# A change to a kernel

A Trainium2 kernel in raw Bass. Each change is traced through the code before it is run; then its result is given, and at the end why.

## The inputs

From the reference program:

~~~python
kernel_name = 'mk_decoder_postln_d4_seqx_r8_480f0d'
~~~

The reference program's inputs, by name, type and shape:

~~~text
x: float32 [8, 256, 256]
ctx_2048: float32 [8, 64, 256]
mask_BxS2_bk0: bool [8, 64]
L0_attn_W_qkv: float32 [768, 256]
L0_attn_b_qkv: float32 [768]
L0_attn_W_out: float32 [256, 256]
L0_attn_b_out: float32 [256]
L0_xattn_Wq: float32 [256, 256]
L0_xattn_bq: float32 [256]
L0_xattn_Wkv: float32 [256, 512]
L0_xattn_bkv: float32 [512]
L0_xattn_Wp: float32 [256, 256]
L0_xattn_bp: float32 [256]
L0_ffn_w1: float32 [704, 256]
L0_ffn_w2: float32 [704, 256]
L0_ffn_w3: float32 [256, 704]
L1_attn_w_qkv: float32 [5120, 256]
L1_attn_w_o: float32 [256, 2048]
L1_attn_q_norm_w: float32 [128]
L1_attn_q_norm_b: float32 [128]
L1_attn_k_norm_w: float32 [128]
L1_attn_k_norm_b: float32 [128]
L1_xattn_wq: float32 [256, 256]
L1_xattn_bq: float32 [256]
L1_xattn_wkv: float32 [512, 256]
L1_xattn_bkv: float32 [512]
L1_xattn_wp: float32 [256, 256]
L1_xattn_bp: float32 [256]
L1_ffn_w1: float32 [1024, 256]
L1_ffn_g1: float32 [256]
L1_ffn_w2: float32 [1024, 256]
L1_ffn_g2: float32 [256]
L1_ffn_w3: float32 [256, 1024]
L1_ffn_g3: float32 [1024]
L2_attn_Wq: float32 [256, 256]
L2_attn_Wk: float32 [256, 256]
L2_attn_Wv: float32 [256, 256]
L2_attn_Wo: float32 [256, 256]
L2_attn_rms_w: float32 [256]
L2_xattn_Wq: float32 [256, 256]
L2_xattn_Wg: float32 [256, 256]
L2_xattn_bg: float32 [256]
L2_xattn_Wkv: float32 [512, 256]
L2_xattn_Wo: float32 [256, 256]
L2_ffn_gate_w: float32 [1024, 256]
L2_ffn_gate_b: float32 [1024]
L2_ffn_val_w: float32 [1024, 256]
L2_ffn_val_b: float32 [1024]
L2_ffn_out_w: float32 [256, 1024]
L2_ffn_out_b: float32 [256]
L3_attn_Wq: float32 [256, 4096]
L3_attn_Wk: float32 [256, 512]
L3_attn_Wv: float32 [256, 512]
L3_attn_Wo: float32 [4096, 256]
L3_attn_q_norm_w: float32 [128]
L3_attn_k_norm_w: float32 [128]
L3_ffn_w_gate: float32 [1024, 256]
L3_ffn_w_up: float32 [1024, 256]
L3_ffn_w_down: float32 [256, 1024]
~~~

## The kernel

This version passes the check below. Parts that the changes do not touch are left out, as marked.

~~~python
from contextlib import ExitStack
import numpy as np
import concourse.bass as bass
from concourse import mybir
P = 128
SEQS = 8
TOK = 256
TT = TOK // P
DM = 256
KC = DM // P
CTX = 64
HEADS = 16
DH = DM // HEADS
PAD = 32
PCH = HEADS * PAD // P
# ... lines 16 to 28 left out
AX = mybir.AxisListType
BLOBS = [
# ... lines 31 to 54 left out
class Views(dict):
    def __init__(self, tile, entries):
        at = 0
# ... lines 58 to 66 left out
class Counted:
    def __init__(self, eng, own):
        self.eng, self.own, self.count = eng, own, {}
    def __call__(self, ins, sem=None, free=False):
        sem = self.own if sem is None else sem
        ins.then_inc(sem, 1)
        self.count[id(sem)] = self.count.get(id(sem), 0) + 1
        if not free:
            self.eng.wait_ge(sem, self.count[id(sem)])
class Core:
    def __init__(self, nc, ctx):
# ... lines 78 to 81 left out
        self.X = self.sb("X", [P, (SEQS + 2) * TT, DM])
        self.const = self.sb("const", [P, width(CONSTS)])
        self.k = Views(self.const, CONSTS)
        self.idb = self.sb("idb", [P, P], BF16)
# ... lines 86 to 96 left out
        self.oT = self.sb("oT", [P, KC, TOK])
# ... lines 98 to 101 left out
        self.ps = ctx.enter_context(nc.psum_tensor("ps", [P, 8, 512], F32))
        self.loaded = [ctx.enter_context(nc.semaphore(f"loaded_{name}")) for name, _ in BLOBS]
    def sb(self, name, shape, dt=F32):
        return self.ctx.enter_context(self.nc.sbuf_tensor("s_" + name, shape, dt))
    def bank(self, n, dt=F32):
        b = self.ps[:, n, :]
        return b if dt is F32 else b.bitcast(dt)
class Sublayer:
    def __init__(self, core, n):
# ... lines 111 to 116 left out
        (self.x_copied, self.xT_made, self.xT_ready, self.y_made, self.var_ready, self.rstd_ready,
         self.vec_step, self.on_ready, self.oT_made, self.oT_ready, self.y_read) = self.sem(
# ... lines 119 to 124 left out
    def sb(self, name, shape, dt=F32):
        return self.ctx.enter_context(self.nc.sbuf_tensor(f"{self.tag}_{name}", shape, dt))
    def sem(self, *names):
        new = [self.ctx.enter_context(self.nc.semaphore(f"{self.tag}_{name}")) for name in names]
        self.sems += new
        return new
# ... lines 131 to 139 left out
    def pe_turn_x(self, pe, bank=0, t=0):
# ... lines 141 to 147 left out
    def act_xT(self, a, bank=0, t=0):
        c = self.core
        a.wait_ge(self.xT_made, t + 1)
        a.copy(c.XT[:], c.bank(bank).rearrange("p (k t) -> p k t", k=KC)).then_inc(self.xT_ready, 1)
# ... lines 152 to 162 left out
    def pe_project_on(self, pe, w, bank=1, t=0, tiles=range(TT)):
# ... lines 164 to 170 left out
    def act_oT(self, a, turn_bank=2, t=0):
        c = self.core
        a.wait_ge(self.oT_made, t + 1)
        a.copy(c.oT[:], c.bank(turn_bank).rearrange("p (k t) -> p k t", k=KC)).then_inc(self.oT_ready, 1)
    def vec_norm(self, v, i, bank, bias=None, apart=False):
# ... lines 176 to 198 left out
    def vec_norm_scale(self, v, at, t=0):
# ... lines 200 to 205 left out
    def vec_add_y(self, v, at, bank, bias, t=0):
# ... lines 207 to 248 left out
        last = pe.matmul(out, lhs(k), rhs(k), start=(k == 0), stop=(k == n - 1))
    return last
def causal_scores(pe, c, bank, q, k, K=slice(0, P)):
# ... lines 252 to 255 left out
        last = pe.matmul(out[:, j * P:(j + 1) * P], c.idb[:], c.causal[:], start=False, stop=True)
# ... lines 257 to 261 left out
def sublayer_l0_attn(core, n, prefetch):
    nc, c = core.nc, core
    PAIRS = HEADS // 2
    U = SEQS * PAIRS
# ... lines 266 to 281 left out
    with Sublayer(core, n) as S:
        w = S.w
        qT = S.sb("qT", [P, 2, 2, KC, TOK])
        kT = S.sb("kT", [P, 2, KC, TOK])
# ... lines 286 to 289 left out
        nmx = S.sb("negmax", [P, 4, TT, 2])
        ri = S.sb("rsums", [P, TT, HEADS])
        Xb = c.Xc
        (xb_ready, side_made, side_act, side_vec, scores_made, max_ready, exp_ready, turned, first_ready, second_ready,
         o_made, o_ready) = S.sem("xb_ready", "side_made", "side_act", "side_vec", "scores_made", "max_ready", "exp_ready",
# ... lines 295 to 300 left out
        def pe_side(pe, x):
            what, i = x
            m = number[x]
            if m:
                pe.wait_ge(side_act, act_through(steps[m - 1]))
                pe.wait_ge(side_vec, vec_through(steps[m - 1]))
# ... lines 307 to 310 left out
            elif what in ("Q", "K"):
                at = 0 if what == "Q" else KC
# ... lines 313 to 332 left out
            last.then_inc(side_made, 1)
        def act_side(a, x):
# ... lines 335 to 337 left out
            a.wait_ge(side_made, number[x] + 1)
# ... lines 339 to 345 left out
            last.then_inc(side_act, 1)
        def vec_side(v, x):
# ... lines 348 to 351 left out
            e.wait_ge(side_made, number[x] + 1)
# ... lines 353 to 370 left out
        with nc.Block() as block:
# ... lines 372 to 375 left out
            def _(pe):
                def scores(p):
                    i, m, ch, e = quad(p)
                    if p % PAIRS == 0:
                        pe.wait_ge(side_act, act_through(("K", i)))
                        pe.wait_ge(side_vec, vec_through(("Q", i)))
                    if p >= 2:
                        pe.wait_ge(exp_ready, p - 1)
# ... lines 384 to 392 left out
                    last.then_inc(scores_made, 1)
                def turn(p):
                    pe.wait_ge(exp_ready, p + 1)
                    if p:
                        pe.wait_ge(first_ready, p)
                        pe.wait_ge(second_ready, p)
                    for x in range(2):
                        last = turn_probs(pe, c.bank(4 + x), pr[:, p % 4, x, :], c.k["ident"])
                    last.then_inc(turned, 1)
                def values(q):
# ... lines 403 to 405 left out
                    if m == 0:
                        pe.wait_ge(side_vec, vec_through(("V", i)))
# ... lines 408 to 414 left out
                    last.then_inc(o_made, 1)
# ... lines 416 to 428 left out
            def _(a):
                def exps(p):
                    a.wait_ge(max_ready, p + 1)
                    if p >= 4:
                        a.wait_ge(turned, p - 3)
# ... lines 434 to 438 left out
                    last.then_inc(exp_ready, 1)
                def take_first(p):
                    a.wait_ge(turned, p + 1)
                    if p >= 4:
                        a.wait_ge(o_made, p // 2 - 1)
                    a.copy(prT[:, p // 2 % 2, 2 * (p % 2), :], c.bank(4)[:, 0:3 * P]).then_inc(first_ready, 1)
                def take_out(q):
                    a.wait_ge(o_made, q + 1)
                    a.copy(OT[:, q // 4 % 2, q % 4, :], c.bank(6)[:, 0:TOK]).then_inc(o_ready, 1)
# ... lines 448 to 460 left out
            def _(eng):
                v = Counted(eng, S.vec_step)
                def maxima(p):
                    eng.wait_ge(scores_made, p + 1)
                    s = c.ps[:, 2 * (p % 2):2 * (p % 2) + 2, :]
                    v(eng.tensor_reduce(nmx[:, p % 4, 0, :], s[:, :, 0:P], AX.X, ALU.max, negate=True), free=True)
                    v(eng.tensor_reduce(nmx[:, p % 4, 1, :], s[:, :, P:3 * P], AX.X, ALU.max, negate=True), max_ready, free=True)
                def take_second(p):
                    eng.wait_ge(turned, p + 1)
                    if p >= 4:
                        eng.wait_ge(o_made, p // 2 - 1)
# ... lines 472 to 474 left out
                for b in range(2):
                    for j in range(TT):
                        v(eng.memset(heads_of(V[:, b, j, :])[:, :, DH:DH + 1], 1.0), free=True)
                for x in steps[:4]:
                    vec_side(v, x)
                for s in SLOTS:
# ... lines 481 to 486 left out
                    i = s // PAIRS - 1
                    if s % PAIRS == 7 and i >= 0:
                        S.vec_norm_scale(v, i + 1, i)
            @block.gpsimd
            def _(g):
                g.wait_ge(S.loaded, 16)
                for i in range(SEQS):
                    if i:
                        g.wait_ge(side_vec, vec_through(("Y", i - 1)))
# ... lines 496 to 501 left out
def quantize_heads(v, x, am, sc, inv, tmp):
    e = v.eng
    v(e.tensor_reduce(am, heads_of(x), AX.X, ALU.max, apply_absolute_value=True))
    v(e.tensor_scalar(sc, am, 1.0 / 127.0, 1e-8, ALU.mult, ALU.max))
    v(e.reciprocal(inv, sc))
    v(e.tensor_tensor(heads_of(tmp), heads_of(x), spread(inv, DH), ALU.mult))
    v(e.tensor_scalar(tmp, tmp, MAGIC, MAGIC, ALU.add, ALU.subtract))
def sublayer_l0_cross(core, n, prefetch):
    nc, c = core.nc, core
    KEYS = SEQS * CTX
    KT = KEYS // P
    ROWS = 4 * DH
    QCH = HEADS * ROWS // P
    PAIRS = TT * HEADS // 2
# ... lines 516 to 522 stand in the diff
    for s in SLOTS:
        if s % PAIRS in STEP_AT:
            what, ahead = STEP_AT[s % PAIRS]
            i = s // PAIRS + ahead
            if 0 <= i < SEQS:
                step_at[s] = (what, i)
                steps.append((what, i))
    number = {x: m for m, x in enumerate(steps)}
    BY_ACT, BY_VEC = ("X", "T0", "T1", "oT"), ("Q", "Y")
    def act_through(x):
# ... lines 533 to 548 stand in the diff
        ks = S.sb("kscale", [P, 2, HEADS])
        rq = S.sb("rq", [P, TT, HEADS * ROWS], BF16)
        kT = S.sb("kT", [P, QCH, KEYS], BF16)
        qT = S.sb("qT", [P, 2, QCH, TOK], BF16)
        vT = S.sb("vT", [P, KC, KEYS])
        V = S.sb("V", [P, KT, DM], BF16)
# ... lines 555 to 571 stand in the diff
        K_TURN_BANK = (6, 0, 6, 1)
        def parts(j):
            return rq[:, j, :].rearrange("p (h r d) -> p r h d", h=HEADS, r=4)
        def turn_rows(pe, bank, j):
            for ch in range(QCH):
                last = pe.transpose(c.bank(bank, BF16)[:, ch * P:(ch + 1) * P], rq[:, j, ch * P:(ch + 1) * P], c.idb[:])
            return last
        def rows_of(bank):
            return c.bank(bank, BF16).rearrange("p (c t) -> p c t", c=QCH)
        def place(p):
            b, r = p // PAIRS, p % PAIRS
            return b, r // (PAIRS // TT), r % (PAIRS // TT)
        def pe_side(pe, x):
            what, i = x
            m = number[x]
            if m:
                pe.wait_ge(side_act, act_through(steps[m - 1]))
                pe.wait_ge(side_vec, vec_through(steps[m - 1]))
# ... lines 590 to 596 left out
            elif what in ("T0", "T1"):
                j = int(what[1])
                pe.wait_ge(q_parts, TT * i + j + 1)
                last = turn_rows(pe, 7, j)
            elif what == "oT":
# ... lines 602 to 605 left out
            else:
                for j in range(TT):
                    last = project(pe, halves[:, j, :], lambda k: c.oT[:, k, j * P:(j + 1) * P], lambda k: w["wp"][:, k, :])
            last.then_inc(side_made, 1)
        def act_side(a, x):
# ... lines 611 to 613 left out
            a.wait_ge(side_made, number[x] + 1)
            if what == "X":
                last = a.copy(c.XT[:], halves)
            elif what == "oT":
                last = a.copy(c.oT[:], halves)
            else:
                j = int(what[1])
                last = a.copy(qT[:, i % 2, :, j * P:(j + 1) * P], rows_of(7))
            last.then_inc(side_act, 1)
        def vec_side(v, x):
# ... lines 624 to 627 left out
            e.wait_ge(side_made, number[x] + 1)
            if what == "Q":
                if i:
                    e.wait_ge(q_parts, TT * i)
                v(e.tensor_tensor(row[:], halves, over(w["bq"], TT), ALU.add), side_vec)
                v(e.tensor_reduce(am[:], heads_of(flat(row[:]), 2 * HEADS), AX.X, ALU.max, apply_absolute_value=True))
                v(e.tensor_scalar(qs[:, i % 2, :], am[:], DH ** -0.5 / 127.0, 1e-8, ALU.mult, ALU.max))
                v(e.reciprocal(inv[:], qs[:, i % 2, :]))
                v(e.tensor_scalar(inv[:], inv[:], DH ** -0.5, None, ALU.mult), q_scaled)
            else:
                e.wait_ge(xb_ready, i + 1)
                v(e.tensor_tensor(c.R[:], Xb[:], halves, ALU.add), side_vec)
                S.vec_norm_stats(v)
        def pool_q(p, i):
            g = p.eng
            g.wait_ge(q_scaled, i + 1)
            if i:
                g.wait_ge(side_made, number["T1", i - 1] + 1)
            else:
                g.wait_ge(k_turned, KT)
            p(g.tensor_tensor(heads_of(flat(tmp[:]), 2 * HEADS), heads_of(flat(row[:]), 2 * HEADS), spread(inv[:], DH), ALU.mult))
            p(g.tensor_scalar(tmp[:], tmp[:], MAGIC, MAGIC, ALU.add, ALU.subtract))
            for j in range(TT):
                for part in range(3):
                    p(g.tensor_copy(parts(j)[:, part], heads_of(tmp[:, j, :])), q_parts if part == 2 else None, free=True)
        with nc.Block() as block:
# ... lines 654 to 659 stand in the diff
                    b, j, m = place(p)
                    if p == 0:
                        pe.wait_ge(kT_ready, KT)
# ... lines 663 to 698 stand in the diff
                for t in range(KT):
                    project(pe, c.bank(t)[:, 0:DM], lambda k: ctxT[:, k, t * P:(t + 1) * P],
                            lambda k: w["wk"][:, k, :]).then_inc(k_made, 1)
                for f in range(KC):
                    project(pe, c.bank(4 + f), lambda k: w["wv"][:, k, f * P:(f + 1) * P],
                            lambda k: ctxT[:, k, :]).then_inc(v_made, 1)
                for x in steps[:2]:
                    pe_side(pe, x)
                for t in range(KT):
# ... lines 708 to 712 left out
                pe.wait_ge(k_rows, KT)
                for t in range(KT):
                    for f in range(KC):
                        last = pe.transpose(c.bank(2 + t // 2)[:, (t % 2) * DM + f * P:(t % 2) * DM + (f + 1) * P],
                                            vT[:, f, t * P:(t + 1) * P], c.k["ident"])
                    if t % 2:
                        last.then_inc(v_turned, 1)
                for x in steps[2:4]:
                    pe_side(pe, x)
# ... lines 722 to 729 stand in the diff
                        values(s - VALUE_LAG)
            @block.scalar
            def _(a):
                def exps(p):
                    b, j, m = place(p)
                    a.wait_ge(max_ready, p + 1)
                    if p >= 3:
# ... lines 737 to 750 stand in the diff
                    a.activation(vT[:, f, :], c.bank(4 + f), ACT.Identity, bias=w["bv"][:, f:f + 1]).then_inc(vT_ready, 1)
                act_side(a, steps[0])
                for f in range(KC):
                    a.wait_ge(v_scaled, f + 1)
                    a.activation(vT[:, f, :], vT[:, f, :], ACT.Identity, bias=c.magic[:, 0:1], scale=vsc[:, f, 2:3]).then_inc(v_round, 1)
                for t in range(KT):
                    a.wait_ge(k_turned, t + 1)
                    a.copy(kT[:, :, t * P:(t + 1) * P], rows_of(K_TURN_BANK[t])).then_inc(kT_ready, 1)
                for x in steps[1:4]:
                    act_side(a, x)
# ... lines 761 to 768 stand in the diff
            def _(eng):
                v = Counted(eng, S.vec_step)
# ... lines 771 to 787 stand in the diff
                        eng.wait_ge(side_act, act_through(("oT", b - 1)))
                    v(eng.tensor_tensor(heads_of(flat(c.On[:]), 2 * HEADS), heads_of(c.bank(6), 2 * HEADS), spread(ri[:], DH), ALU.mult), o_read)
                    eng.sem_inc(S.on_ready, 1)
                eng.wait_ge(S.loaded, 16)
                for t in range(KT):
                    x = kx[:, t % 2, :]
                    eng.wait_ge(k_made, t + 1)
                    if t >= 2:
# ... lines 796 to 798 left out
                    v(eng.tensor_tensor(heads_of(x), heads_of(tmp[:, 0, :]), spread(ks[:, 0, :], DH), ALU.mult), k_rows)
                for f in range(KC):
                    eng.wait_ge(vT_ready, f + 1)
                    a_, s_, i_ = (vsc[:, f, x:x + 1] for x in range(3))
                    v(eng.tensor_reduce(a_, vT[:, f, :], AX.X, ALU.max, apply_absolute_value=True))
                    v(eng.tensor_scalar(s_, a_, 1.0 / 127.0, 1e-8, ALU.mult, ALU.max))
                    v(eng.reciprocal(i_, s_), v_scaled)
                vec_side(v, steps[1])
                for f in range(KC):
                    v(eng.tensor_scalar(w["wp"][:, f, :], w["wp"][:, f, :], vsc[:, f, 1:2], None, ALU.mult))
                for t in range(0, KT, 2):
                    eng.wait_ge(v_turned, t // 2 + 1)
                    v(eng.tensor_scalar(flat(V[:, t:t + 2, :]), c.bank(2 + t // 2), MAGIC, None, ALU.subtract), v_ready)
                    eng.sem_inc(v_ready, 1)
# ... lines 813 to 820 stand in the diff
                    if i >= 0 and s % PAIRS == VALUE_LAG - 1:
                        outputs(i)
                    if i >= 0 and s % PAIRS == 13:
                        S.vec_norm_scale(v, i + 1, i)
            @block.gpsimd
            def _(g):
                p = Counted(g, pool_step)
# ... lines 828 to 834 stand in the diff
                    x = kx[:, t % 2, :]
                    g.wait_ge(k_rows, t + 1)
                    if t >= 2:
                        g.wait_ge(k_turned, t - 1)
                    for part in range(3):
                        o = parts(t % 2)[:, part]
                        p(g.tensor_copy(o, heads_of(x)))
# ... lines 842 to 845 left out
                for s in SLOTS:
                    if 0 <= s - 1 < U:
                        steps_of(s - 1)
                    i = s // PAIRS
                    if s % PAIRS == 2 and i + 1 < SEQS:
                        pool_q(p, i + 1)
                    if i and s % PAIRS == 8:
                        if i > 1:
                            g.wait_ge(side_vec, vec_through(("Y", i - 2)))
                        g.tensor_tensor(Xb[:], c.X[:, i * TT:(i + 1) * TT, :], over(w["bp"], TT), ALU.add).then_inc(xb_ready, 1)
                    if i and s % PAIRS == 11:
                        S.pool_rstd(g, i - 1)
        S.clear()
def mean_abs(S, parts, count, tot, mean, junk):
    nc, c = S.nc, S.core
    M = len(parts)
    sums_ready, last_sum_ready, sums_made = S.sem("sums_ready", "last_sum_ready", "sums_made")
# ... lines 863 to 869 left out
    def vector(v):
        e = v.eng
        e.wait_ge(S.loaded, 16)
        for m, part in enumerate(parts[:-1]):
            v(e.tensor_reduce(tot[:, m:m + 1], part, AX.X, ALU.add, apply_absolute_value=True), sums_ready)
# ... lines 875 to 877 left out
def ternary_weights(S, parts, outs, scale, inv):
    c = S.core
    inv_ready, part_rounded = S.sem("inv_ready", "part_rounded")
    def scalar(a):
        a.wait_ge(inv_ready, 1)
        for m, part in enumerate(parts):
            if m:
                a.activation(part, part, ACT.Identity, bias=c.magic[:, 0:1], scale=inv[:, m:m + 1]).then_inc(part_rounded, 1)
    def vector(v):
        e = v.eng
        v(e.reciprocal(inv[:, 0:len(parts)], scale[:, 0:len(parts)]), inv_ready)
# ... lines 889 to 896 left out
def flat(ap):
    return ap.rearrange("p a b -> p (a b)")
def sublayer_l0_ffn(core, n, prefetch):
# ... lines 900 to 903 left out
    with Sublayer(core, n) as S:
# ... lines 905 to 908 left out
        gates_made, sig_ready, h_ready = S.sem("gates_made", "sig_ready", "h_ready")
        parts = [flat(w["w1"]), flat(w["w2"]), flat(w["w3"])]
        mean_pe, mean_act, mean_vec = mean_abs(S, parts, F704 * DM, tot, mean, flat(hT[:, 0])[:, 0:parts[2].shape[1]])
# ... lines 912 to 1018 left out
def sublayer_ternary_ffn(core, n, prefetch, kind):
# ... lines 1020 to 1027 left out
    with Sublayer(core, n) as S:
# ... lines 1029 to 1050 left out
        (tanh_ready, ln_ready, xi_ready, xi_turned, xiT_ready, xsum_ready, xmean_ready, xrr_ready,
         gu_made, pre_ready, silu_ready, gu_used, hsum_ready, hmean_ready, hrr_ready, u_ready, u_turned, uT_ready, had_made,
         hscale_ready, hround_ready, hi_ready, hi_turned, hiT_ready, y_tile) = S.sem(
# ... lines 1054 to 1060 left out
        with nc.Block() as block:
# ... lines 1062 to 1068 left out
            def _(a):
# ... lines 1070 to 1072 left out
                if norms:
                    a.wait_ge(tanh_ready, 1)
                    for m, part in enumerate(parts):
                        a.activation(part, part, ACT.Tanh, scale=inv[:, m:m + 1]).then_inc(tanh_ready, 1)
                    a.activation(lnp[:, 0:3], mean[:, 0:3], ACT.Ln, bias=c.ones[:, 0:1]).then_inc(ln_ready, 1)
                    a.activation(lnm[:, 0:3], mean[:, 0:3], ACT.Ln, bias=c.ones[:, 0:1], scale=-1.0).then_inc(ln_ready, 1)
# ... lines 1079 to 1095 left out
        def whole(v, out, scratch, sem, free=False):
            v(v.eng.tensor_scalar(out, scratch, MAGIC, levels - 1.0 if hadamard else levels, ALU.subtract, ALU.min), sem, free)
        def row(t):
            return c.X[:, TT + t, :]
        with nc.Block() as block:
# ... lines 1101 to 1161 left out
            def _(a):
# ... lines 1163 to 1166 left out
                def silu(t, hf):
# ... lines 1168 to 1171 left out
                    else:
# ... lines 1173 to 1175 left out
                        a.activation(gt[:, g % 2, :], c.bank(1 + 2 * (g % 2)), ACT.Silu,
                                     scale=f[:, t, 0:1]).then_inc(silu_ready, 1)
                if norms:
                    square_input(0)
                for s in range(NT + 3):
# ... lines 1181 to 1185 left out
                    if hadamard and 2 <= s < NT + 2:
                        a.wait_ge(u_turned, s - 1)
                        a.copy(flat(uT[:]), c.ps[:, 5:7, :].rearrange("p a b -> p (a b)")).then_inc(uT_ready, 1)
                    if s >= 3:
                        a.wait_ge(hi_turned, s - 2)
                        a.copy(hiT[:, (s - 3) % 2, :], c.bank(7, BF16)).then_inc(hiT_ready, 1)
# ... lines 1192 to 1204 left out
                    if 2 <= s < NT + 2:
# ... lines 1206 to 1210 left out
                        a.activation(qh[:], x, ACT.Identity, bias=c.magic[:, 0:1],
                                     scale=rc[:, s - 2, 2:3]).then_inc(hround_ready, 1)
# ... lines 1213 to 1344 left out
def sublayer_l1_cross(core, n, prefetch):
    nc, c = core.nc, core
    HC = HEADS // KC
    PAIRS = HEADS // 2
    VW = 2 * DH + 2
    U = TT * KC
    NS = SEQS
    with Sublayer(core, n) as S:
# ... lines 1353 to 1357 left out
        kT = S.sb("kT", [P, KC, SEQS + 1, CTX])
# ... lines 1359 to 1361 left out
        qT = S.sb("qT", [P, 2, KC, TOK])
        pr = S.sb("pr", [P, 2, HC * CTX])
        pT = S.sb("pT", [P, 2, HC * CTX])
# ... lines 1365 to 1368 left out
        (w_ready, w_turned, w_taken, ctx_ready, kv_made, xq_ready, q_made, q_ready, kd_ready, vd_ready, scores_made, diff_ready,
         exp_ready, turned, turned_ready, o_made, o_read) = S.sem(
            "w_ready", "w_turned", "w_taken", "ctx_ready", "kv_made", "xq_ready", "q_made", "q_ready", "kd_ready", "vd_ready",
            "scores_made", "diff_ready", "exp_ready", "turned", "turned_ready", "o_made", "o_read")
        def quantize_rows(v, out, x, sem):
# ... lines 1374 to 1379 left out
            for k in range(TT):
                v(e.tensor_scalar(out[:, k, :], tmp[:, k, :], MAGIC, sc[:, k:k + 1], ALU.subtract, ALU.mult), sem, free=k == 0)
# ... lines 1382 to 1399 left out
        def pool_keys_values(g, b, at):
# ... lines 1401 to 1403 left out
            g.tensor_copy(Vd[:, b].rearrange("p g c -> p (g c)"), Vall[:, at].rearrange("p g c -> p (g c)")).then_inc(vd_ready, 1)
        rows = [w["wq"][:, t:t + 1, :] for t in range(KC)] + [w["wp"][:, t:t + 1, :] for t in range(KC)]
        with nc.Block() as block:
# ... lines 1407 to 1459 left out
            def _(a):
                for t in range(len(rows)):
                    a.wait_ge(w_turned, t + 1)
                    out = (wqT if t < KC else wpT)[:, :, (t % KC) * P:(t % KC + 1) * P]
                    a.copy(out, c.bank(6 + t % 2)[:, 0:KC * P].rearrange("p (k t) -> p k t", k=KC)).then_inc(w_taken, 1)
# ... lines 1465 to 1475 left out
        with nc.Block() as block:
            @block.tensor
            def _(pe):
                def scores(u):
# ... lines 1480 to 1485 left out
                    pe.matmul(c.bank(4 + u % 2), qT[:, b % 2, ch, j * P:(j + 1) * P], kd[:, b % 2, ch].rearrange("p h m -> p (h m)"),
                              start=True, stop=True).then_inc(scores_made, 1)
                def turn(u):
                    pe.wait_ge(exp_ready, u + 1)
                    if u:
                        pe.wait_ge(turned_ready, u)
                    for g in range(4):
                        last = pe.transpose(c.bank(3)[:, g * P:(g + 1) * P], pr[:, u % 2, g * P:(g + 1) * P], c.k["ident"])
                    last.then_inc(turned, 1)
                def values(u):
                    b, j, ch = u // U, u // KC % TT, u % KC
                    pe.wait_ge(turned_ready, u + 1)
                    if b and u % U == 0:
                        pe.wait_ge(vd_ready, b)
                        pe.wait_ge(o_read, b)
# ... lines 1501 to 1504 left out
                    last.then_inc(o_made, 1)
# ... lines 1506 to 1526 left out
            def _(a):
                def take(u):
                    a.wait_ge(turned, u + 1)
                    if u >= 2:
                        a.wait_ge(o_made, u - 1)
                    a.copy(pT[:, u % 2, :], c.bank(3)).then_inc(turned_ready, 1)
                for u in range(NS * U + 1):
                    b, r = u // U, u % U
                    if u < NS * U:
                        a.wait_ge(diff_ready, u + 1)
                        a.activation(pr[:, u % 2, :], pr[:, u % 2, :], ACT.Exp).then_inc(exp_ready, 1)
# ... lines 1538 to 1544 left out
            def _(eng):
                v = Counted(eng, S.vec_step)
                def differences(u):
                    eng.wait_ge(scores_made, u + 1)
                    s_ = c.bank(4 + u % 2).rearrange("p (h m) -> p h m", h=HC)
                    v(eng.tensor_reduce(mx[:, u % U, :], s_, AX.X, ALU.max))
                    if u >= 2:
                        eng.wait_ge(turned, u - 1)
                    v(eng.tensor_tensor(pr[:, u % 2, :].rearrange("p (h m) -> p h m", h=HC), s_, spread(mx[:, u % U, :], CTX),
                                        ALU.subtract), diff_ready, free=True)
                def outputs(b):
                    eng.wait_ge(o_made, U * (b + 1))
# ... lines 1557 to 1563 left out
                    eng.sem_inc(o_read, 1)
# ... lines 1565 to 1582 left out
            def _(g):
                for b in range(NS):
                    if b:
                        g.wait_ge(scores_made, U * b)
                        g.wait_ge(o_made, U * b)
# ... lines 1588 to 1591 left out
def sublayer_grouped_attn(core, n, prefetch, kind):
    nc, c = core.nc, core
    gated = kind == "L1A"
    H = 16 if gated else 32
    KV, REP = 4, H // 4
    NG = H // 4
    HALF = WIDE // 2
    U = SEQS * H
# ... lines 1600 to 1612 left out
    before = {(i, g): tasks[k - 1][1:] if k else None for k, (_, i, g) in enumerate(tasks)}
# ... lines 1614 to 1633 left out
    with Sublayer(core, n) as S:
# ... lines 1635 to 1652 left out
        qT = S.sb("qT", [P, 2, 4, TOK])
        kT = S.sb("kT", [P, 2, KV, TOK])
        V = S.sb("V", [P, 2, TT, KV * WIDE])
        if gated:
            at = width(BLOBS[n + 1][1])
# ... lines 1658 to 1661 left out
        nmx, sm, ri = (S.sb(x, [P, H, TT]) for x in ("negmax", "sums", "rsums"))
        (v_made, v_ready, rows_made, sq_ready, stat_ready, pow_ready, nmr_ready, normed,
         rot_ready, side_made, side_taken, scores_made, max_ready, exp_ready, probs_ready, probs_turned, probsT_ready,
         o_made, o_used, part_made, part_added) = S.sem(
# ... lines 1666 to 1687 left out
        def pe_side(pe, x):
# ... lines 1689 to 1708 left out
            last.then_inc(side_made, 1)
        def act_side(a, x):
            what, i, g, b = x
            a.wait_ge(side_made, side_order[x] + 1)
            if what == "X":
                a.copy(XT(i)[:].rearrange("p k t -> p (k t)"), c.bank(2)).then_inc(side_taken, 1)
            elif what == "half":
                dst = kT[:, i % 2] if g == "K" else qT[:, g % 2]
                a.copy(dst[:, 2 * b:2 * b + 2, :].rearrange("p h t -> p (h t)"), c.bank(2)).then_inc(side_taken, 1)
            else:
                if i:
                    a.wait_ge(o_used, (i - 1) * H + g + 2)
                a.activation(GT[:, g:g + 2, :].rearrange("p h t -> p (h t)"), c.bank(2), ACT.Tanh, scale=0.5).then_inc(side_taken, 1)
# ... lines 1722 to 1731 left out
        def act_norm(a, i, g, j):
# ... lines 1733 to 1736 left out
            for s in range(4):
                last = a.activation(qn[:, j, s * P:(s + 1) * P], c.bank(j)[:, s * P:(s + 1) * P], ACT.Identity,
                                    scale=rstd[:, j, 4 * slot(g) + s:4 * slot(g) + s + 1], bias=nmr[:, j, s:s + 1])
            last.then_inc(normed, 1)
        def act_take_values(a, i, j):
            a.wait_ge(v_made, TT * i + j + 1)
            a.copy(V[:, i % 2, j, :], c.bank(j)).then_inc(v_ready, 1)
# ... lines 1744 to 1766 left out
        def vec_rotate(v, i, g, j):
# ... lines 1768 to 1773 left out
            if r >= 2:
                pi, pg = turned_tasks[r - 2]
                e.wait_ge(side_made, side_order["half", pi, pg, 1] + 1)
# ... lines 1777 to 1795 left out
        with nc.Block() as block:
# ... lines 1797 to 1800 left out
            def _(pe):
                def scores(u):
# ... lines 1803 to 1806 left out
                    if u >= 2:
                        pe.wait_ge(max_ready, u - 1)
                    bank = c.bank(4 + u % 2)
                    pe.matmul(bank[:, 0:P], qT[:, g % 2, s, 0:P], kT[:, i % 2, h // REP, 0:P], start=True, stop=True)
                    pe.matmul(bank[:, P:3 * P], qT[:, g % 2, s, P:TOK], kT[:, i % 2, h // REP, :], start=True,
                              stop=True).then_inc(scores_made, 1)
                def turn(u):
                    pe.wait_ge(probs_ready, u + 1)
                    if u:
                        pe.wait_ge(probsT_ready, u)
                    turn_probs(pe, c.bank(6), pr[:, u % 4, :], c.k["ident"]).then_inc(probs_turned, 1)
                def values(u):
# ... lines 1819 to 1826 left out
                    pe.matmul(c.bank(7)[:, P:TOK], V[:, i % 2, 1, d], prT[:, u % 2, TOK:TOK + P], start=False,
                              stop=True).then_inc(o_made, 1)
# ... lines 1829 to 1854 left out
            def _(a):
                def exps(u):
                    a.wait_ge(max_ready, u + 1)
# ... lines 1858 to 1860 left out
                    for j in range(TT):
                        cols = slice(0, P) if j == 0 else slice(P, 3 * P)
                        last = a.activation(pr[:, u % 4, cols], ms[:, u % 2, cols], ACT.Exp, bias=nmx[:, h, j:j + 1],
                                            scale=-1.0, accum_out=sm[:, h, j:j + 1])
                    last.then_inc(exp_ready, 1)
                def take_probs(u):
                    a.wait_ge(probs_turned, u + 1)
                    if u >= 2:
                        a.wait_ge(o_made, u - 1)
                    a.copy(prT[:, u % 2, :], c.bank(6)[:, 0:3 * P]).then_inc(probsT_ready, 1)
                def take_out(u):
                    a.wait_ge(o_made, u + 1)
                    if u >= 4:
                        a.wait_ge(part_made, u - 3)
                    a.copy(OT[:, u % 4, :], c.bank(7)[:, 0:TOK]).then_inc(o_used, 1)
# ... lines 1876 to 1895 left out
            def _(eng):
                v = Counted(eng, S.vec_step)
                def maxima(u):
# ... lines 1899 to 1902 left out
                    eng.wait_ge(scores_made, u + 1)
                    if u >= 2:
                        eng.wait_ge(exp_ready, u - 1)
                    s = c.bank(4 + u % 2)
                    for j in range(TT):
                        cols = slice(0, P) if j == 0 else slice(P, 3 * P)
                        last = eng.tensor_tensor_reduce(
                            out=ms[:, u % 2, cols], in0=s[:, cols], in1=hidden[:, P - j * P:2 * P],
                            scale=-1.0 if gated else nrs[:, j, 4 + h:5 + h], scalar=3e38, op0=ALU.add, op1=ALU.min,
# ... lines 1912 to 1915 left out
                def normalize(u):
                    eng.wait_ge(exp_ready, u + 1)
# ... lines 1918 to 1923 left out
                def take_out(u):
                    i, h = u // H, u % H
                    eng.wait_ge(o_made, u + 1)
# ... lines 1927 to 1985 left out
def sublayer_l2_attn(core, n, prefetch):
    nc, c = core.nc, core
    HALF = DH // 2
    U = HEADS // 2
    NS = SEQS
    with Sublayer(core, n) as S:
# ... lines 1992 to 1996 left out
        qT = S.sb("qT", [P, 2, 2, PCH, TOK])
# ... lines 1998 to 2004 left out
        (qk_made, v_made, v_ready, rp_ready, decayed, turned, turned_ready, kv_made, kv_ready, scores_made, sd_ready, o_made,
         o_ready, var2_ready, rs_ready) = S.sem(
# ... lines 2007 to 2027 left out
        def act_v(a, b, t=0):
            a.wait_ge(v_made, t + 1)
            for j in range(TT):
                a.copy(heads_of(V[:, b, j, :])[:, :, 0:DH], heads_of(c.bank(1)[:, j * DM:(j + 1) * DM])).then_inc(v_ready, 1)
# ... lines 2032 to 2035 left out
        def pe_piece(pe, x, t=0):
# ... lines 2037 to 2043 left out
            for ch in range(2 if x < 4 else PCH):
                for j in range(TT if x < 4 else 1):
                    src = rp[:, x // 2, j, (x % 2 * 2 + ch) * P:(x % 2 * 2 + ch + 1) * P] if x < 4 else qr[:, ch * P:(ch + 1) * P]
                    at = ch * TOK + j * P if x < 4 else ch * P
                    last = pe.transpose(bank[:, at:at + P], src, c.k["ident"])
            last.then_inc(turned, 1)
        def act_piece(a, b, x, t=0):
            a.wait_ge(turned, 5 * t + x + 1)
            dst = qT[:, b, x // 2, x % 2 * 2:x % 2 * 2 + 2, :] if x < 4 else qd[:]
            a.copy(dst.rearrange("p c t -> p (c t)"), c.bank((6, 2)[x % 2])).then_inc(turned_ready, 1)
# ... lines 2054 to 2078 left out
        def vec_sum(v, at, t=0):
# ... lines 2080 to 2123 left out
        with nc.Block() as block:
            @block.tensor
            def _(pe):
# ... lines 2127 to 2129 left out
                def scores(u):
# ... lines 2131 to 2135 left out
                    at, chunks = heads(u)
# ... lines 2137 to 2141 left out
                    last.then_inc(scores_made, 1)
                def values(u):
                    b = u // U
                    at, chunks = heads(u)
# ... lines 2146 to 2159 left out
                    last.then_inc(o_made, 1)
# ... lines 2161 to 2188 left out
            def _(a):
                def take_outputs(m):
                    a.wait_ge(o_made, 4 * m + 4)
# ... lines 2192 to 2211 left out
            def _(eng):
                v = Counted(eng, S.vec_step)
                def decay(u):
                    eng.wait_ge(scores_made, u + 1)
                    if u >= 3:
                        eng.wait_ge(o_made, u - 2)
# ... lines 2218 to 2261 left out
def sublayer_l2_cross(core, n, prefetch):
    nc, c = core.nc, core
    HC = HEADS // KC
    CW = P + HC
    NS = SEQS
    with Sublayer(core, n) as S:
# ... lines 2268 to 2271 left out
        KV = S.sb("KV", [P, 2, KC, CW])
# ... lines 2273 to 2276 left out
        (kv_made, k_min, k_exp, k_ready, sum_made, sum_ready, kv_copied, q_made, q_min, q_exp, q_ready, g_made, g_sum, g_ready,
         o_made) = S.sem(
            "kv_made", "k_min", "k_exp", "k_ready", "sum_made", "sum_ready", "kv_copied", "q_made", "q_min", "q_exp", "q_ready", "g_made",
            "g_sum", "g_ready", "o_made")
        with nc.Block() as block:
# ... lines 2282 to 2285 left out
            def _(pe):
# ... lines 2287 to 2292 left out
                for s_ in range(SEQS):
                    at = slice(CTX * (s_ % 2), CTX * (s_ % 2) + CTX)
# ... lines 2295 to 2301 left out
            def _(a):
                for m in range(SEQS // 2):
                    a.wait_ge(k_min, m + 1)
                    a.activation(ke[:, m], km[:, m], ACT.Exp).then_inc(k_exp, 1)
# ... lines 2306 to 2433 left out
def sublayer_l3_cross(core, n, prefetch):
    nc, c = core.nc, core
    NS = SEQS
    with Sublayer(core, n) as S:
# ... lines 2438 to 2445 left out
        pT = S.sb("pT", [CTX, TT, P])
        nmx, sm, ri = (S.sb(x, [P, 2, TT]) for x in ("negmax", "sums", "rsums"))
        ci_ready, scores_made, max_ready, exp_ready, turned, turned_ready = S.sem(
# ... lines 2449 to 2678 left out
def kernel(**inputs):
# ... lines 2680 to 2690 left out
    def blob(entries, part):
        flat = [np.asarray(part[name]).reshape(P, -1) if name in part else np.zeros((P, columns(shape)), np.float32)
# ... lines 2693 to 2705 left out
~~~

## The check

Each version is built for the chip and then run in the instruction-level simulator with its race detector on. The run must end, and the outputs must be finite and agree with the reference within bounds. A version can fail by a data race, a semaphore race, a deadlock, NaN or inf, wrong values, a read of memory that it has not written, or a refusal by the build. The simulator fills memory that was never written with NaN and refuses most reads of bytes that still belong to an earlier tile.

## Change 1, to the kernel above

~~~diff
--- before.py
+++ after.py
@@ -516,7 +516,7 @@
     U = SEQS * PAIRS
     SLOTS = range(U + PAIRS)
     LN255 = float(np.log(255.0))
-    TURN_LAG, VALUE_LAG = 3, 5
+    VALUE_LAG = 6
     STEP_AT = {0: ("X", 1), 1: ("Q", 1), 6: ("T0", 1), 7: ("T1", 1), 9: ("oT", -1), 10: ("Y", -1)}
     steps = [("X", 0), ("Q", 0), ("T0", 0), ("T1", 0)]
     step_at = {}
@@ -533,16 +533,10 @@
         return sum(y[0] in BY_ACT for y in steps[:number[x] + 1])
     def vec_through(x):
         return sum(y[0] in BY_VEC for y in steps[:number[x] + 1])
-    def by_vec(p):
-        return p % 2 == 1
-    def act_turns(p):
-        return (p + 1) - (p + 1) // 2
-    def vec_turns(p):
-        return (p + 1) // 2
     with Sublayer(core, n) as S:
         w = S.w
         row = S.sb("row", [P, TT, DM])
-        kx = S.sb("kx", [P, 2, DM])
+        kx = c.oT
         tmp = S.sb("tmp", [P, TT, DM])
         am, inv = (S.sb(x, [P, 2 * HEADS]) for x in ("am", "inv"))
         qs = S.sb("qscale", [P, 2, 2 * HEADS])
@@ -555,17 +549,18 @@
         vsc = S.sb("vsc", [P, KC, 4])
         pf = S.sb("pf", [P, 3, 2, KEYS])
         ph = S.sb("ph", [P, 4, 2, KEYS], BF16)
-        pT = S.sb("pT", [P, 3, 2, KEYS], BF16)
+        pT = S.sb("pT", [P, 4, 2, KEYS], BF16)
         nmx, nms = (S.sb(x, [P, 4, 2]) for x in ("negmax", "bias"))
         sm = S.sb("sums", [P, 2, 2 * HEADS])
         ri = S.sb("rsums", [P, 2 * HEADS])
         Xb = c.Xc
         (k_made, k_rows, k_parts, k_turned, kT_ready, v_made, vT_ready, v_scaled, v_round, v_turned, v_ready, zeroed, xb_ready,
-         q_scaled, q_parts, side_made, side_act, side_vec, scores_made, max_ready, exp_ready, steps_ready, turned,
-         act_turned, vec_turned, o_made, o_read, pool_step) = S.sem(
+         q_scaled, q_parts, side_made, side_act, side_vec, scores_made, max_ready, exp_ready, steps_ready,
+         o_made, o_read, pool_step) = S.sem(
             "k_made", "k_rows", "k_parts", "k_turned", "kT_ready", "v_made", "vT_ready", "v_scaled", "v_round", "v_turned",
             "v_ready", "zeroed", "xb_ready", "q_scaled", "q_parts", "side_made", "side_act", "side_vec", "scores_made",
-            "max_ready", "exp_ready", "steps_ready", "turned", "act_turned", "vec_turned", "o_made", "o_read", "pool_step")
+            "max_ready", "exp_ready", "steps_ready", "o_made", "o_read", "pool_step")
+        turned = S.sem("turned_0", "turned_1", "turned_2", "turned_3")
         ctxT = c.k["cT"].rearrange("p k b m -> p k (b m)")
         side = c.bank(7)
         halves = side.rearrange("p (j d) -> p j d", j=2)
@@ -654,6 +649,12 @@
             @block.sync
             def _(sp):
                 prefetch(sp)
+                for p in range(U):
+                    sp.wait_ge(steps_ready, p + 1)
+                    if p >= 4:
+                        sp.wait_ge(o_made, p - 3)
+                    sp.dma_start_transpose(out=pT[:, p % 4].rearrange("p x (t q) -> p (x t) q", q=P), in_=flat(ph[:, p % 4])).then_inc(
+                        turned[p % 4], 16)
             @block.tensor
             def _(pe):
                 def scores(p):
@@ -663,36 +664,21 @@
                         pe.wait_ge(v_ready, KT)
                     if p % PAIRS == 0:
                         pe.wait_ge(side_act, act_through(("T1", b)))
-                    if p >= 2:
-                        pe.wait_ge(exp_ready, p - 1)
+                    if p >= 3:
+                        pe.wait_ge(exp_ready, p - 2)
                     for x in range(2):
                         r = slice(ROWS * x, ROWS * x + ROWS)
-                        last = pe.matmul(c.bank(2 * (p % 2) + x), qT[r, b % 2, m, j * P:(j + 1) * P], kT[r, m, :], start=True, stop=True)
+                        last = pe.matmul(c.bank(2 * (p % 3) + x), qT[r, b % 2, m, j * P:(j + 1) * P], kT[r, m, :], start=True, stop=True)
                     last.then_inc(scores_made, 1)
-                def turn(p):
-                    pe.wait_ge(steps_ready, p + 1)
-                    if p >= 2:
-                        if by_vec(p - 2):
-                            pe.wait_ge(vec_turned, vec_turns(p - 2))
-                        else:
-                            pe.wait_ge(act_turned, act_turns(p - 2))
-                    o = c.bank(4 + p % 2, BF16)
-                    for x in range(2):
-                        for t in range(KT):
-                            last = pe.transpose(o[:, x * KEYS + t * P:x * KEYS + (t + 1) * P], ph[:, p % 4, x, t * P:(t + 1) * P], c.idb[:])
-                    last.then_inc(turned, 1)
                 def values(p):
                     b, j, m = place(p)
-                    if by_vec(p):
-                        pe.wait_ge(vec_turned, vec_turns(p))
-                    else:
-                        pe.wait_ge(act_turned, act_turns(p))
+                    pe.wait_ge(turned[p % 4], 16 * (p // 4 + 1))
                     if b and p % PAIRS == 0:
                         pe.wait_ge(o_read, b)
                     for x in range(2):
                         h = 2 * m + x
                         for t in range(KT):
-                            last = pe.matmul(c.bank(6)[:, j * DM + h * DH:j * DM + (h + 1) * DH], pT[:, p % 3, x, t * P:(t + 1) * P],
+                            last = pe.matmul(c.bank(6)[:, j * DM + h * DH:j * DM + (h + 1) * DH], pT[:, p % 4, x, t * P:(t + 1) * P],
                                              V[:, t, h * DH:(h + 1) * DH], start=(t == 0), stop=(t == KT - 1))
                     last.then_inc(o_made, 1)
                 pe.wait_ge(S.loaded, 16)
@@ -722,8 +708,6 @@
                 for s in SLOTS:
                     if s < U:
                         scores(s)
-                    if 0 <= s - TURN_LAG < U:
-                        turn(s - TURN_LAG)
                     if s in step_at:
                         pe_side(pe, step_at[s])
                     if 0 <= s - VALUE_LAG < U:
@@ -737,14 +721,9 @@
                         a.wait_ge(steps_ready, p - 2)
                     for x in range(2):
                         at = j * HEADS + 2 * m + x
-                        last = a.activation(pf[:, p % 3, x, :], c.bank(2 * (p % 2) + x), ACT.Exp, scale=qs[:, b % 2, at:at + 1],
+                        last = a.activation(pf[:, p % 3, x, :], c.bank(2 * (p % 3) + x), ACT.Exp, scale=qs[:, b % 2, at:at + 1],
                                             bias=nms[:, p % 4, x:x + 1], accum_out=sm[:, b % 2, at:at + 1])
                     last.then_inc(exp_ready, 1)
-                def take(p):
-                    a.wait_ge(turned, p + 1)
-                    if p >= 3:
-                        a.wait_ge(o_made, p - 2)
-                    a.copy(flat(pT[:, p % 3]), c.bank(4 + p % 2, BF16)).then_inc(act_turned, 1)
                 a.wait_ge(S.loaded, 16)
                 for f in range(KC):
                     a.wait_ge(v_made, f + 1)
@@ -761,8 +740,6 @@
                 for s in SLOTS:
                     if s < U:
                         exps(s)
-                    if 0 <= s - TURN_LAG < U and not by_vec(s - TURN_LAG):
-                        take(s - TURN_LAG)
                     if s in step_at:
                         act_side(a, step_at[s])
             @block.vector
@@ -771,17 +748,13 @@
                 def maxima(p):
                     b, j, m = place(p)
                     eng.wait_ge(scores_made, p + 1)
-                    v(eng.tensor_reduce(nmx[:, p % 4, :], c.ps[:, 2 * (p % 2):2 * (p % 2) + 2, :], AX.X, ALU.max, negate=True))
+                    v(eng.tensor_reduce(nmx[:, p % 4, :], c.ps[:, 2 * (p % 3):2 * (p % 3) + 2, :], AX.X, ALU.max, negate=True))
                     for x in range(2):
                         at = j * HEADS + 2 * m + x
                         v(eng.tensor_scalar(nms[:, p % 4, x:x + 1], nmx[:, p % 4, x:x + 1], qs[:, b % 2, at:at + 1], LN255,
                                             ALU.mult, ALU.add), max_ready if x else None, free=True)
-                def take(p):
-                    eng.wait_ge(turned, p + 1)
-                    if p >= 3:
-                        eng.wait_ge(o_made, p - 2)
-                    v(eng.tensor_copy(flat(pT[:, p % 3]), c.bank(4 + p % 2, BF16)), vec_turned, free=True)
                 def outputs(b):
+                    eng.wait_ge(exp_ready, PAIRS * (b + 1))
                     v(eng.reciprocal(ri[:], sm[:, b % 2]))
                     eng.wait_ge(o_made, PAIRS * (b + 1))
                     if b:
@@ -813,8 +786,6 @@
                 for s in SLOTS:
                     if s < U:
                         maxima(s)
-                    if 0 <= s - TURN_LAG < U and by_vec(s - TURN_LAG):
-                        take(s - TURN_LAG)
                     if s in step_at:
                         vec_side(v, step_at[s])
                     i = s // PAIRS - 1
@@ -828,7 +799,7 @@
                 def steps_of(u):
                     g.wait_ge(exp_ready, u + 1)
                     if u >= 4:
-                        g.wait_ge(turned, u - 3)
+                        g.wait_ge(turned[u % 4], 16 * (u // 4))
                     p(g.tensor_scalar(ph[:, u % 4], pf[:, u % 3], MAGIC, MAGIC, ALU.add, ALU.subtract), steps_ready, free=True)
                 p(g.memset(rq[:], 0.0))
                 for t in range(KT):
~~~

### Trace

1. The hunks, in order.
 - Constants: `TURN_LAG` goes and `VALUE_LAG` goes from 5 to 6.
 - Helpers `by_vec`, `act_turns` and `vec_turns` go; `kx` becomes `c.oT`.
 - `pT` grows from 3 to 4 slots. Semaphores `turned`, `act_turned` and `vec_turned` go; a list `turned` of four arrives.
 - SP: a loop of 128 transposing DMAs from `ph` to `pT`.
 - PE: scores use banks `2 * (p % 3) + x` (0 to 5) with the wait `exp_ready, p - 2`. `turn` goes, and `values` waits on `turned[p % 4]`.
 - ACT: `exps` reads the new banks; `take` goes.
 - DVE: `maxima` reads the new banks, `take` goes, and `outputs` gains a wait on `exp_ready`.
 - Pool: `steps_of` waits on `turned[u % 4]`.

2. Constants. PAIRS = 2*16//2 = 16, U = 128, SLOTS = 0..143, KEYS = 512, KT = 4, ROWS = 64. The last `values(127)` is issued in slot 133. `outputs(b)` runs at slot 16(b+1)+5, and `values(16b+15)` is issued at 16b+21, the same slot. The `oT` step is at residue 9, after it. The lag agrees everywhere.

3. Space. `kx` was [P, 2, 256] fp32, 2048 B per partition. The added `pT` slot is 2*512*2 = 2048 B. Net growth is zero.

4. `kx = c.oT`. The shape [P, KC, TOK] is [P, 2, 256] fp32, so `kx[:, t % 2, :]` has the old form. DVE writes it before `k_rows` and Pool reads it before `k_parts`. Could ACT's `a.copy(c.oT[:], halves)` reach it early? The first `oT` step is at slot 25. Before it, `exps(3)` waits `steps_ready` 1, which Pool raises after all its `kx` copies, each waited on by `p(...)`. PE's first use of `oT` comes after that copy. This closes.

5. DMA operands. The source `flat(ph[:, p % 4])` is [128, 1024] bf16; the destination is [128, 8, 128] bf16 in SBUF. The transpose table asks for HWDGE, an SBUF destination, a 2-byte dtype, partitions in a multiple of 16 and 32-byte alignment. The first four hold, and slot offsets are multiples of 2048 B; the tensors' own base addresses are not printed. Block c = 4x+t gives out[key, c, q] = ph[q, x, t*128+key]. `values` reads `pT[:, p % 4, x, t * P:(t + 1) * P]`, which is that block. The old PE transpose put the same block at `x*KEYS + t*P`. The builder's rule for a three-dimensional output is not printed.

6. Two transpose streams? The Trainium skill's DMA page says transposes from different streams corrupt each other. All 128 are issued from `sp`, one stream, and a transpose beside ordinary prefetch DMAs needs nothing.

7. DMA semaphores. The same page asks for one semaphore per in-flight slot. DMA 0..3 use `turned[0..3]`. DMA 4 waits `o_made` 1, so `values(0)` has run, and that had waited `turned[0] >= 16`. DMA 4 therefore starts on a semaphore standing at 16. At p = 66: `turned[2]` must reach 16*17 = 272, and DMA 66 waits `o_made` 63, `values(62)`, which had waited 256. At p = 127: `turned[3]` reaches 512, waited on by PE, so nothing is outstanding at the clear. No wait can be met by parts of two DMAs.

8. `pT` and `ph` reuse. DMA p overwrites slot p%4 after `o_made >= p-3`, so `values(p-4)` is complete. Pool's `steps_of(4)` overwrites `ph` slot 0 after `turned[0] >= 16`; `steps_of(66)` waits `turned[2] >= 256`, which is DMA 62. The read of `ph` by DMA p follows `steps_ready >= p+1`. All closed.

9. Score banks. p = 0, 1, 2, 3 use banks 0/1, 2/3, 4/5, 0/1. `scores(3)` waits `exp_ready` 1, so `exps(0)` is done, and `exps(0)` followed `max_ready` 1, raised after the waited `tensor_reduce`. At p = 70: `exp_ready` 68 means `exps(67)`, the same bank pair. Bank 6 stays with values and bank 7 with side steps, so no overlap.

10. First use of banks 4/5 by `scores(2)`. The prologue's values are read there by ACT's `activation(vT...)`. ACT issues those before its `kT` copies, and PE's `kT_ready, KT` wait at p = 0 covers them through ACT's strict FIFO. Banks 2/3 hold the turned V, read by DVE; `v_ready, KT` needs both tensor_scalars (2 from instructions, 2 from `sem_inc`), so 4 implies both. Banks 0/1 are covered by `kT_ready` 4. Closed.

11. Does the looser scores wait expose the `nms`/`nmx` slots? `maxima(p+4)` waits `scores_made` p+5; `scores(p+4)` waited `exp_ready` p+2, so `exps(p)` and `exps(p+1)` are done. Closed.

12. Does it expose `qs`? At slot 16b+1 DVE writes `qs[:, (b+1) % 2]`, last read by `exps(16b-1)`. `scores(16b+1)` now waits only `exp_ready` 16b-1, which covers up to `exps(16b-2)`, one short. Another chain exists: `vec_side` waits `side_made` for Q, and PE's Q step waits `side_act` through X of the same sequence. ACT issues that copy in slot 16b after `exps(16b)`. With b = 1: the copy of X(2) follows `exps(16)`, and `exps(15)` precedes both on a strict FIFO queue. The write is ordered.

13. `sm` and `ri`. `outputs(b)` now begins with `eng.wait_ge(exp_ready, PAIRS * (b + 1))`, so all 32 accumulations are complete before the reciprocal. Is `sm[:, b % 2]` rewritten early? `exps(16(b+2))` needs its `max_ready`, which DVE raises after `outputs(b)`. Closed.

14. `pf`: `exps(p)` waits `steps_ready` p-2, so `steps_of(p-3)` has read the slot. `qT`: T0/T1 of b+1 overwrite the half read by scores of b-1; ACT waits `side_made`, raised by PE after those scores. Both still ordered without the removed takes.

15. Hang check around slot 16b+5, b = 1. DVE waits `o_made` 16. PE's `values(15)` in slot 21 follows `scores(21)`, which needs `exp_ready` 19, served by `maxima(18)`, already issued. DMA 15 needs `steps_ready` 16 (Pool slot 16) and `o_made` 12. PE's `values(16)` in slot 22 waits `o_read` 1 from DVE slot 21. Pool slot 18 waits `q_scaled` from DVE slot 17, whose Q step needs ACT slot 16. Slots 25 and 26 take `on_ready` from slot 21; Pool slot 27 waits on norm statistics made in DVE slot 26. Every dependency points to an earlier or the same slot in a workable order. The drain slots 128..143 need no new scores. SP runs `prefetch(sp)` first; its body is left out.

16. Numbers: `ph` holds integers up to about 255, exact in bf16, and the transpose only moves them. `outputs` and `V` are unchanged.

17. Weighing. No fault is met. The riskiest new access is the DMA write to `pT[:, p % 4]`, closed by `sp.wait_ge(o_made, p - 3)` and PE's wait on `turned[p % 4]`. The closest call was `qs`, closed by the X copy in ACT's queue. What remains open is the builder's handling of the three-dimensional transposed output. The forecast is a pass.

Verdict before the run: it passes the check (chance of passing: 80 in 100).

### Result

The version passed the check. It also gave the right result on a Trainium2 chip.

## Why change 1 passed

A near version failed with a semaphore race:

~~~text
SemaphoreRace: PE (I-3975) waits for semaphore $171 L0X_turned >= 16, which can be met by SP (I-3457) (incremented it to 16) and also by SP (I-3459) (incremented it to 32): on hardware the wait may pass after either.
~~~

From that version to this one:

~~~diff
--- before.py
+++ after.py
@@ -556,9 +556,10 @@
         Xb = c.Xc
         (k_made, k_rows, k_parts, k_turned, kT_ready, v_made, vT_ready, v_scaled, v_round, v_turned, v_ready, zeroed, xb_ready,
-         q_scaled, q_parts, side_made, side_act, side_vec, scores_made, max_ready, exp_ready, steps_ready, turned,
+         q_scaled, q_parts, side_made, side_act, side_vec, scores_made, max_ready, exp_ready, steps_ready,
          o_made, o_read, pool_step) = S.sem(
             "k_made", "k_rows", "k_parts", "k_turned", "kT_ready", "v_made", "vT_ready", "v_scaled", "v_round", "v_turned",
             "v_ready", "zeroed", "xb_ready", "q_scaled", "q_parts", "side_made", "side_act", "side_vec", "scores_made",
-            "max_ready", "exp_ready", "steps_ready", "turned", "o_made", "o_read", "pool_step")
+            "max_ready", "exp_ready", "steps_ready", "o_made", "o_read", "pool_step")
+        turned = S.sem("turned_0", "turned_1", "turned_2", "turned_3")
         ctxT = c.k["cT"].rearrange("p k b m -> p k (b m)")
         side = c.bank(7)
@@ -653,5 +654,6 @@
                     if p >= 4:
                         sp.wait_ge(o_made, p - 3)
-                    sp.dma_start_transpose(out=pT[:, p % 4].rearrange("p x (t q) -> p (x t) q", q=P), in_=flat(ph[:, p % 4])).then_inc(turned, 16)
+                    sp.dma_start_transpose(out=pT[:, p % 4].rearrange("p x (t q) -> p (x t) q", q=P), in_=flat(ph[:, p % 4])).then_inc(
+                        turned[p % 4], 16)
             @block.tensor
             def _(pe):
@@ -671,5 +673,5 @@
                 def values(p):
                     b, j, m = place(p)
-                    pe.wait_ge(turned, 16 * (p + 1))
+                    pe.wait_ge(turned[p % 4], 16 * (p // 4 + 1))
                     if b and p % PAIRS == 0:
                         pe.wait_ge(o_read, b)
@@ -753,4 +755,5 @@
                                             ALU.mult, ALU.add), max_ready if x else None, free=True)
                 def outputs(b):
+                    eng.wait_ge(exp_ready, PAIRS * (b + 1))
                     v(eng.reciprocal(ri[:], sm[:, b % 2]))
                     eng.wait_ge(o_made, PAIRS * (b + 1))
@@ -797,5 +800,5 @@
                     g.wait_ge(exp_ready, u + 1)
                     if u >= 4:
-                        g.wait_ge(turned, 16 * (u - 3))
+                        g.wait_ge(turned[u % 4], 16 * (u // 4))
                     p(g.tensor_scalar(ph[:, u % 4], pf[:, u % 3], MAGIC, MAGIC, ALU.add, ALU.subtract), steps_ready, free=True)
                 p(g.memset(rq[:], 0.0))
~~~

The place most easily broken is the completion count of the transposing DMAs. SP may have four of them in flight, because `sp.wait_ge(o_made, p - 3)` begins only at p = 4. The Trainium skill's DMA page states the rule: a DMA's completion is up to 16 separate increments, and two in-flight DMAs that share a semaphore can fill each other's count.

The near version used one `turned` with `.then_inc(turned, 16)`. Its message names PE waiting for `L0X_turned >= 16`, which either of two SP instructions can meet. These are likely DMA 0 and DMA 1, with PE in `values(0)`; the message gives only ids.

Here the increment goes to `turned[p % 4]`, and PE waits for `16 * (p // 4 + 1)`. The next user of that semaphore, DMA p+4, waits `o_made` p+1. That count means `values(p)` is done, and it had already waited for the full count. For p = 66, SP waits `o_made` 63; `values(62)` waited 256, and DMA 66 brings 272. Pool's wait, `16 * (u // 4)`, names the same completed DMA u-4. At most one DMA per semaphore is therefore outstanding, and no partial sum can release PE or Pool early. The near version on a chip: not run.

The trace in hindsight. Step 7 decided it for the semaphore race, with step 8 for the reuse of `pT` and `ph`. Its recounts hold: 16, 256, 272 and 512.

One phrase is false. Step 16 says "`outputs` and `V` are unchanged", but Change 1 adds a wait at the head of `outputs`; only its arithmetic is unchanged.

Step 5 left the tensors' base alignment and the builder's view of the three-dimensional output open; the pass and the correct chip result settle both for this kernel. Step 6 knows a single transposing stream only from printed lines, since the body of `prefetch` is left out. Step 12's chain through the X copy relies on ACT's strict FIFO order.

To carry over. When PE transposes are replaced by DMAs with several in flight, and each is waited for separately, check that each in-flight slot has its own semaphore, and that the next DMA on that semaphore is ordered after the consumer's wait for the previous full count, or after all the increments which that wait counts.
